# A change to a kernel

A Trainium2 kernel in raw Bass. Each change is traced through the code before it is run; then its result is given, and at the end why.

## The inputs

From the reference program:

~~~python
kernel_name = 'mk_xattn_ffn_d2_seqx_r2_418c9f'
~~~

The reference program's inputs, by name, type and shape:

~~~text
x: float32 [8, 100, 512]
ctx_1024: float32 [8, 722, 512]
L0_xattn_q_w: float32 [512, 512]
L0_xattn_q_b: float32 [512]
L0_xattn_k_w: float32 [512, 512]
L0_xattn_k_b: float32 [512]
L0_xattn_v_w: float32 [512, 512]
L0_xattn_v_b: float32 [512]
L0_xattn_o_w: float32 [512, 512]
L0_xattn_o_b: float32 [512]
L0_ffn_gamma: float32 [512]
L0_ffn_beta: float32 [512]
L0_ffn_Wg: float32 [8, 512]
L0_ffn_bg: float32 [8]
L0_ffn_W1: float32 [8, 2048, 512]
L0_ffn_b1: float32 [8, 2048]
L0_ffn_W2: float32 [8, 512, 2048]
L0_ffn_b2: float32 [8, 512]
L1_xattn_ln_g: float32 [512]
L1_xattn_ln_b: float32 [512]
L1_xattn_Wq: float32 [512, 1024]
L1_xattn_Wkv: float32 [512, 2048]
L1_xattn_Wm: float32 [512, 1024]
L1_xattn_Wo: float32 [1024, 512]
L1_xattn_bo: float32 [512]
L1_ffn_w_router: float32 [8, 512]
L1_ffn_w_gate: float32 [8, 1024, 512]
L1_ffn_w_up: float32 [8, 1024, 512]
L1_ffn_w_down: float32 [8, 512, 1024]
L1_ffn_ln_gamma: float32 [512]
L1_ffn_ln_beta: float32 [512]
~~~

## The kernel

This version passes the check below. Parts that the changes do not touch are left out, as marked.

~~~python
from contextlib import ExitStack
import numpy as np
import concourse.bass as bass
from concourse import mybir
F32 = mybir.dt.float32
F32R = mybir.dt.float32r
I32 = mybir.dt.int32
U32 = mybir.dt.uint32
ALU = mybir.AluOpType
ACT = mybir.ActivationFunctionType
AX = mybir.AxisListType.X
B, T, D, S = 8, 100, 512, 722
# ... lines 13 to 42 left out
        self.ps = ctx.enter_context(nc.psum_tensor("banks", [128, 8, 512], F32))
# ... lines 44 to 171 left out
def front(k, ahead0):
    nc, a, ps = k.nc, k.a, k.ps
# ... lines 174 to 176 left out
    with ExitStack() as c:
        w = dict(zip("vokq", ahead0.raw))
        qb, kb, vb = (k.sb(c, f"a0_{n}b", [128, DC]) for n in "qkv")
        ob = k.sb(c, "a0_ob", [T, D])
        wv, wo = zip(ahead0.hi, ahead0.lo)
# ... lines 182 to 198 left out
        y_hi, y_lo = (k.sb(c, f"a0_y_{part}", [128, DC, T], F32R) for part in ("hi", "lo"))
# ... lines 200 to 230 left out
        vd, vs = k.sem("a0_v_done"), k.sem("a0_v_ready")
# ... lines 232 to 242 left out
        raw_in = [k.sem(f"e0_raw_in{q}") for q in range(ahead0.LOADED)]
        e_hi, rows_in = k.sem("e0_hi_ahead"), k.sem("e0_rows_in")
# ... lines 245 to 249 left out
        with nc.Block() as block:
            @block.sync
            def _(sp):
# ... lines 253 to 299 left out
                for q in range(ahead0.LOADED):
# ... lines 301 to 308 left out
                    sp.dma_start(ahead0.raw[q][:], a[ahead0.names[q][0]][ahead0.names[q][1]]).then_inc(raw_in[q], 16)
# ... lines 310 to 312 left out
                sp.dma_start(ahead0.xs[:], k.rows[0][0:CAP, :].rearrange("(s p) d -> p s d", p=128)).then_inc(rows_in, 16)
                for q in range(ahead0.LOADED):
# ... lines 315 to 319 left out
            def _(pool):
# ... lines 321 to 375 left out
            def _(pe):
# ... lines 377 to 398 left out
                            o = 2 * T * (mo % 2)
                            mm = nc.tensor.matmul(ps[:, 6 + half, o:o + 2 * T],
                                                  w[which][:, cc, 128 * mo:128 * mo + 128], src[g % 2][:, cc, :],
                                                  start=cc == 0, stop=cc == DC - 1)
                    mm.then_inc(pj, 1)
                def scores(b):
                    g, i = b // 2, b % 2
                    pe.wait_ge(pjs, 4 * g + 4)
                    if b >= 1:
                        pe.wait_ge(ts, 4 * b)
                    if b >= 2:
                        pe.wait_ge(rx, b - 1)
                    if b == 0:
                        pe.wait_ge(rounded, 2)
                        pe.wait_ge(lbs, 1)
                    cut = slice(T * i, T * i + T)
                    for q in range(4):
                        nc.tensor.matmul(ps[0:T, q, 0:4 * T], ident_r[:], mask_r[:].rearrange("p f t -> p (f t)"),
                                         start=True, stop=False)
                    for f in range(4):
                        for q in range(4):
                            rows_ = slice(HD0 * q, HD0 * q + HD0)
                            mm = nc.tensor.matmul(ps[0:T, q, T * f:T * f + T], qT[g % 2][rows_, f, cut],
                                                  kT[g % 2][rows_, f, cut], start=False, stop=f == 3)
                    mm.then_inc(s, 1)
                def values(b):
                    g, i = b // 2, b % 2
                    if b == 0:
                        pe.wait_ge(wld, 1)
                    else:
                        pe.wait_ge(yn, b)
                    pe.wait_ge(cld, g + 1)
                    split_product(4, (ch[g % 2], cl[g % 2]), slice(T * i, T * i + T), wv).then_inc(vd, 1)
                def output(b):
                    if b == 0:
                        pe.wait_ge(wld, 2)
                        pe.wait_ge(obs, 1)
                    pe.wait_ge(yl, b + 1)
                    split_product(5, (y_hi, y_lo), slice(0, T), wo).then_inc(od, 1)
                def turn_probabilities(b):
                    for q in range(4):
                        pe.wait_ge(e, 4 * b + q + 1)
                        for f in range(4):
                            mm = nc.tensor.transpose(ps[0:T, q, T * f:T * f + T],
                                                     P[:, 4 * q + f, :], k.ident[0:T, 0:T])
                        mm.then_inc(t, 1)
                def attended(b):
                    pe.wait_ge(ts, 4 * b + 4)
                    pe.wait_ge(vs, b + 1)
                    if b >= 1:
                        pe.wait_ge(os_, b)
                    else:
                        pe.wait_ge(obs, 1)
                    for f in range(4):
                        for q in range(4):
                            h = 4 * f + q
                            nc.tensor.matmul(ps[HD0 * q:HD0 * q + HD0, 4, T * f:T * f + T],
                                             v[b % 2][:, HD0 * h:HD0 * h + HD0], PT[:, 4 * q + f, :],
                                             start=True, stop=True)
                    for f in range(4):
                        for q in range(4):
                            mm = nc.tensor.matmul(ps[HD0 * q:HD0 * q + HD0, 5, T * f:T * f + T],
                                                  ones[0:T, 0:HD0], PT[:, 4 * q + f, :], start=True, stop=True)
                    mm.then_inc(ya, 1)
                def route_turn(b):
                    pe.wait_ge(rn, b + 1)
                    pe.wait_ge(ts, 4 * min(b + 1, B - 1) + 1)
                    for cc in range(DC):
                        mm = nc.tensor.transpose(ps[:, 0, T * cc:T * cc + T], rows[:, b, 128 * cc:128 * cc + 128],
                                                 k.ident[0:T, 0:T])
                    mm.then_inc(rt, 1)
                def route_logits(b):
                    pe.wait_ge(rx, b + 1)
                    if b >= 1:
                        pe.wait_ge(rkc, b)
                    for cc in range(DC):
                        mm = nc.tensor.matmul(ps[0:T, 6, 0:E], rxT[:, cc, :], wgg[:, cc, :],
                                              start=cc == 0, stop=cc == DC - 1)
                    mm.then_inc(lg, 1)
                def route_rank(b):
# ... lines 479 to 484 stand in the diff
                project_half(0, "q", 0)
                project_half(0, "q", 1)
                pe.wait_ge(wgs, 1)
                for cc in range(DC):
                    mm = nc.tensor.matmul(ps[0:T, 3, 0:E], ones[:], wgb[:, cc, :], start=cc == 0, stop=cc == DC - 1)
                mm.then_inc(lbm, 1)
                pe.wait_ge(xts, 2)
                turn_x(2, 5)
                pe.wait_ge(pjs, 1)
                project_half(0, "k", 0)
                pe.wait_ge(pjs, 2)
                project_half(0, "k", 1)
                for b in range(B):
                    scores(b)
                    if block_at(b):
# ... lines 500 to 505 stand in the diff
                        pe.wait_ge(w_in["o"], 16)
                        pe.wait_ge(xts, 3)
                        for cc in range(DC):
                            mm = nc.tensor.matmul(ps[0:T, 5, :], vb_wide[:, cc, :], w["o"][:, cc, :],
                                                  start=cc == 0, stop=cc == DC - 1)
                        mm.then_inc(obm, 1)
                    if b >= 2:
                        if block_at(b):
                            pe.wait_ge(pjs, first_half(*block_at(b)) + 1)
                        route_logits(b - 2)
                    if b >= 1:
                        output(b - 1)
                    if b >= 2:
                        route_rank(b - 2)
                    if b + 3 < B:
                        pe.wait_ge(pjs, first_half(*block_at(b)))
                        turn_x(b + 3, 7)
                    turn_probabilities(b)
                    if block_at(b):
                        if b + 3 < B:
                            pe.wait_ge(xts, b + 4)
                        else:
                            pe.wait_ge(pjs, first_half(*block_at(b)))
                        project_half(*block_at(b), 1)
# ... lines 530 to 540 stand in the diff
                stats_own, own = Steps(dve, own_s), Steps(dve, own_r)
                def input_stats(b):
                    dve.wait_ge(x_in[b], 16)
                    stats_own.link(nc.vector.bn_stats(st[:, b, :], k.x[:, b, :]))
                    stats_own.link(nc.vector.bn_aggr(mv[:, b, :], st[:, b, :]))
                    nc.vector.tensor_scalar(rs[:, b:b + 1], mv[:, b, 1:2], EPS, None, ALU.add).then_inc(vin, 1)
                def normalise_rows(b):
                    dve.wait_ge(rin, b + 1)
                    if b >= 2:
                        dve.wait_ge(xt, b - 1)
                    nc.vector.tensor_scalar(xn[b % 2][:], k.x[:, b, :], mv[:, b, 0:1], rs[:, b:b + 1],
                                            ALU.subtract, ALU.mult).then_inc(xnr, 1)
                def projected(g, which, half):
                    if g == 0 and which == "q":
                        dve.wait_ge(qkb_in, 32)
                    dst, bias = (qT, qb) if which == "q" else (kT, kb)
                    if g >= 2:
                        dve.wait_ge(s, 2 * g - 2)
                    dve.wait_ge(pj, first_half(g, which) + half + 1)
                    m = slice(2 * half, 2 * half + 2)
                    nc.vector.tensor_tensor(dst[g % 2][:, m, :],
                                            ps[:, 6 + half, 0:4 * T].rearrange("p (m t) -> p m t", m=2),
                                            bc(bias[:, m], 2 * T), ALU.add).then_inc(pjs, 1)
                def context_low(g):
                    dve.wait_ge(chd, g + 1)
                    nc.vector.tensor_tensor(cl[g % 2][:], ctxT[g % 2][:], ch[g % 2][:].bitcast(F32), ALU.subtract)\
                        .then_inc(cld, 1)
                def weights_low(n, part, name):
                    dve.wait_ge(whd, n)
                    nc.vector.tensor_tensor(part[1][:], w[name][:], part[0][:].bitcast(F32), ALU.subtract)\
                        .then_inc(wld, 1)
                def highest(b):
                    dve.wait_ge(s, b + 1)
                    nc.vector.tensor_reduce(nmax[b % 2][:].rearrange("p (q f) -> p q f", f=4),
                                            ps[0:T, 0:4, 0:4 * T].rearrange("p q (f t) -> p q f t", f=4),
                                            AX, ALU.max, negate=True).then_inc(nm1, 1)
                    dve.wait_ge(nm1, b + 1)
                    if b >= 2:
                        dve.wait_ge(e, 4 * (b - 1))
                    nc.vector.tensor_scalar(nms[b % 2][:], nmax[b % 2][:], HD0 ** -0.5, None, ALU.mult).then_inc(nm, 1)
                def scaled(b):
                    dve.wait_ge(ya, b + 1)
                    nc.vector.reciprocal(rec[:].rearrange("p c t -> p (c t)"), ps[:, 5, 0:DC * T]).then_inc(yr, 1)
                    dve.wait_ge(yr, b + 1)
                    nc.vector.tensor_tensor(y[:].rearrange("p c t -> p (c t)"), ps[:, 4, 0:DC * T],
                                            rec[:].rearrange("p c t -> p (c t)"), ALU.mult).then_inc(yn, 1)
                    dve.wait_ge(yh, b + 1)
                    nc.vector.tensor_tensor(y_lo[:], y[:], y_hi[:].bitcast(F32), ALU.subtract).then_inc(yl, 1)
                def add_output(b):
                    xb = k.x[:, b, :]
                    dve.wait_ge(od, b + 1)
                    dve.wait_ge(obx, b + 1)
                    nc.vector.tensor_tensor(xb, xb, ps[0:T, 5, :], ALU.add).then_inc(os_, 1)
                    dve.wait_ge(os_, b + 1)
                    own.link(nc.vector.bn_stats(k.st[:, b, :], xb))
                    own.link(nc.vector.bn_aggr(rmv[:, b, :], k.st[:, b, :]))
                    own.note(nc.vector.tensor_scalar(rrs[:, b, 0:1], rmv[:, b, 1:2], 1.0 + EPS, EPS * EPS,
                                                     ALU.mult, ALU.add))
                    own.note(nc.vector.tensor_scalar(rrs[:, b, 1:2], rmv[:, b, 1:2], EPS, None, ALU.add))
                    own.settle()
                    dve.sem_inc(rva, 1)
                def route_rows(b):
                    dve.wait_ge(rstd, b + 1)
                    xb = k.x[:, b, :]
                    nc.vector.tensor_scalar(rows[:, b, 0:D], xb, rmv[:, b, 0:1], rrs[:, b, 0:1],
                                            ALU.subtract, ALU.mult).then_inc(rn, 1)
                    own.note(nc.vector.tensor_tensor(rnm[:, b:b + 1], rmv[:, b, 0:1], rrs[:, b, 1:2], ALU.mult))
                    own.link(nc.vector.tensor_scalar(rrs[:, b, 1:2], rrs[:, b, 1:2], 1.0, None, ALU.add))
                    dve.wait_ge(rn, b + 1)
                    nc.vector.tensor_scalar(xb, xb, rrs[:, b, 1:2], rnm[:, b:b + 1], ALU.mult, ALU.subtract)\
                        .then_inc(x_done, 1)
                    dve.wait_ge(x_done, b + 1)
                def route_best(b):
                    dve.wait_ge(lg, b + 1)
                    nc.vector.tensor_tensor(k.logits[:, b, :], ps[0:T, 6, 0:E], lbias[:], ALU.add).then_inc(lgc, 1)
                    dve.wait_ge(lgc, b + 1)
                    r.best_two(nc, own, b, k.logits[:, b, :], sel_r)
                def route_slot(b):
                    dve.wait_ge(rk, b + 1)
                    r.slots(nc, dve, own, b, ps[0:T, 6, 0:E], ps[0:T, 6, E:2 * E], rkc, slotted)
# ... lines 621 to 625 left out
                def expert_weights_low(i):
                    dve.wait_ge(e_hi, i + 1)
                    nc.vector.tensor_tensor(ahead0.lo[i], ahead0.raw[i][:], ahead0.hi[i].bitcast(F32), ALU.subtract)
# ... lines 629 to 644 left out
                weights_low(1, wv, "v")
# ... lines 646 to 650 left out
                for b in range(B):
# ... lines 652 to 664 left out
                    if b == 0:
                        dve.wait_ge(c_in, 32)
                        nc.vector.tensor_copy(vb_wide[:], bc(vb[:], T)).then_inc(vbw, 1)
                        weights_low(2, wo, "o")
# ... lines 669 to 695 left out
            def _(act):
# ... lines 697 to 740 left out
                def expert_weights_high(i):
# ... lines 742 to 746 left out
                    nc.scalar.copy(ahead0.hi[i], ahead0.raw[i][:]).then_inc(e_hi, 1)
# ... lines 748 to 754 left out
                weights_high(wv, "v")
                for b in range(B):
# ... lines 757 to 762 left out
                    if b == 0:
                        weights_high(wo, "o")
# ... lines 765 to 779 left out
def experts(k, layer, first, s1=None):
    nc, a, ps = k.nc, k.a, k.ps
    L = f"e{layer}_"
# ... lines 783 to 792 left out
    with ExitStack() as c:
        def parts(name, ready):
            return [[ready[n] if u == 0 and n < len(ready) else
                     k.sb(c, f"{L}{name}{u}_{n}", [128, 4, 512], F32R)[:] for n in range(CH)] for u in range(2)]
        READY = len(first.hi)
        raw, hi, lo = first.raw, parts("hi", first.hi), parts("lo", first.lo)
# ... lines 799 to 820 left out
        hi_done, lo_done = k.sem(L + "hi_done"), k.sem(L + "lo_done")
# ... lines 822 to 835 left out
        with nc.Block() as block:
            @block.sync
            def _(sp):
# ... lines 839 to 852 left out
                def load(j, e, chunks):
                    for g, i in chunks:
                        q = g * CH + i
                        src = a[ups[i] if i < OUT else f"wout{layer}"][bass.ds(e * FG + g, 1)]
                        sp.wait_ge(lo_done, Q * j + q + 1 + Q - RAW)
                        sp.dma_start(raw[q % RAW][:], src.rearrange("o p c f -> (o p) c f")).then_inc(w_in[q], 16)
                def expert(j):
                    return sp.value_load(k.table[0:1, bass.ds(j, 1)], min_val=0, max_val=E - 1)
                if first.xs is None:
                    rows(0)
                else:
                    sp.sem_inc(x_in, 16)
                if not gated:
                    sp.dma_start(gam[:], a["gam0"]).then_inc(c_in, 16)
                    sp.dma_start(bet[:], a["bet0"]).then_inc(c_in, 16)
                    sp.dma_start(b1[:], a["b1"]).then_inc(b1_in, 16)
                else:
                    sp.dma_start(lb[:], a["bet1"].partition_broadcast(T)).then_inc(lb_in, 16)
                n = sp.value_load(last, min_val=LEAST, max_val=PASSES)
                with sp.Fori(0, n) as j:
                    e = expert(j)
                    load(j, e, [(g, i) for g in range(1, FG) for i in range(CH) if (g, i) not in LATE])
                    if not gated:
                        sp.wait_ge(y_b, j * 2 + 1)
                        sp.dma_start(b2[:], a["b2"][bass.ds(e, 1), :].broadcast_to([128, D])).then_inc(b2_in, 16)
                    rows(j + 1)
                    load(j + 1, expert(j + 1), FIRST + LATE)
                if s1 is not None:
                    for n in range(s1.AHEAD):
                        sp.dma_start(s1.ahead(n), s1.chunk(a, n)).then_inc(ahead, 16)
                    sp.dma_start(s1.gam[:], a["ln_g"]).then_inc(ahead, 16)
                    sp.dma_start(s1.bet[:], a["ln_b"]).then_inc(ahead, 16)
                    sp.wait_ge(ahead, 64)
            @block.gpsimd
            def _(pool):
                pool.iota(dump[:], pattern=[[128, 2]], base=0, channel_multiplier=1,
                          allow_small_or_imprecise_dtypes=True).then_inc(made, 1)
                if gated:
                    pool.wait_ge(lb_in, 16)
                    for b in range(B):
                        pool.tensor_tensor(k.x[:, b, :], k.x[:, b, :], lb[:], ALU.add).then_inc(made, 1)
                    pool.wait_ge(made, 1 + B)
                n = pool.value_load(last, min_val=LEAST, max_val=PASSES)
                pool.sem_inc(y_free, 1)
                with pool.Fori(0, n) as j:
                    for s in range(2):
                        if not gated:
                            pool.wait_ge(y_b, j * 2 + s + 2)
                        elif s == 0:
                            pool.wait_ge(y_v, j + 2)
                        else:
                            pool.wait_ge(y_a, j + 2)
                        if s == 1:
                            pool.wait_ge(y_out, j * 32 + 16)
                        pool.sem_inc(issue, 1)
                        pool.indirect_dma_start(out=k.sums[layer][:, :],
                                                out_offset=bass.IndirectOffsetOnAxis(ap=dest[:, s:s + 1], axis=0),
                                                in_=y[:, s, :], in_offset=None, compute_op=ALU.add).then_inc(y_out, 16)
                    pool.wait_ge(y_out, j * 32 + 32)
                    pool.sem_inc(y_free, 1)
            @block.tensor
            def _(pe):
                n = pe.value_load(last, min_val=LEAST, max_val=PASSES)
                pe.sem_inc(t_done, 1)
                pe.sem_inc(up_done, USED)
                pe.sem_inc(out_done, USED)
                def turn(j):
                    pe.wait_ge(x_in, j * 16 + 16)
                    pe.wait_ge(xf_v, j + 1)
                    pe.wait_ge(xf_a, j + 1)
                    for s in range(2):
                        for cc in range(DC):
                            mm = nc.tensor.transpose(ps[:, 6 + s, 128 * cc:128 * cc + 128],
                                                     xs[:, s, 128 * cc:128 * cc + 128], k.ident[:])
                    mm.then_inc(t_done, 1)
                def second(q, s):
                    wh, wl = hi[q // 4 % 2][OUT], lo[q // 4 % 2][OUT]
                    cut = slice(128 * s, 128 * s + 128)
                    for t, (h, w) in enumerate(((hh, wh), (hh, wl), (hl, wh))):
                        mm = nc.tensor.matmul(ps[:, 4 + s, :], h[q % 4][:, cut], w[:, q % 4, :],
# ... lines 933 to 938 stand in the diff
                            g = kb // 4
                            if kb == 0:
                                pe.wait_ge(xl_done, j + 1 + 1)
                            pe.wait_ge(f_done, NB * j + kb + (3 if gated else 1))
                            cut = slice(128 * (kb % 4), 128 * (kb % 4) + 128)
                            for i in range(len(ups)):
                                if kb % 4 == 0:
                                    pe.wait_ge(lo_done, Q * j + Q + g * CH + i + 1)
                                bank = 2 * i + kb % 2 if gated else kb % 4
                                wh, wl = hi[g % 2][i], lo[g % 2][i]
                                terms = [(w, x, cc) for cc in range(DC) for w, x in ((wh, xh), (wh, xl), (wl, xh))]
                                for t, (w, x, cc) in enumerate(terms):
                                    mm = nc.tensor.matmul(ps[:, bank, 0:CAP], w[:, cc, cut], x[:, cc, :],
                                                          start=t == 0, stop=t == len(terms) - 1)
                            mm.then_inc(up_done, 1)
                        if kb == NB - 3:
                            turn(j + 1)
                        if LAG <= kb < NB + LAG - 2:
                            q = kb - LAG
                            if q == 0:
                                pe.wait_ge(y_v, j + 1)
                                pe.wait_ge(y_a, j + 1)
                            if q % 4 == 0:
                                pe.wait_ge(lo_done, Q * j + Q + (q // 4) * CH + OUT + 1)
                            pe.wait_ge(h_done, NB * j + q + 4 + 1)
                            for s in range(2):
                                mm = second(q, s)
                            mm.then_inc(out_done, 1)
                    for s in range(2):
                        for q in range(NB - 2, NB):
                            if s == 0:
                                pe.wait_ge(h_done, NB * j + q + 4 + 1)
                            mm = second(q, s)
                            if s == 1:
                                mm.then_inc(out_done, 1)
                        if s == 0:
                            mm.then_inc(out_half, 1)
            @block.vector
            def _(dve):
                n = dve.value_load(last, min_val=LEAST, max_val=PASSES)
                dve.sem_inc(xf_v, 1)
                dve.sem_inc(xl_done, 1)
                dve.sem_inc(lo_done, Q + READY)
                dve.sem_inc(h_done, 4)
                dve.sem_inc(y_v, 1)
                if gated:
                    dve.sem_inc(f_done, 4)
                else:
                    dve.sem_inc(y_b, 1)
                    dve.wait_ge(c_in, 32)
                own = Steps(dve, own_v)
                def labelled(j):
                    dve.wait_ge(t_done, j + 2)
                    nc.vector.tensor_copy(label[:], xs[:, :, D:W]).then_inc(label_v, 1)
                def low(j, g, i):
                    q = g * CH + i
                    dve.wait_ge(hi_done, Q * j + q + 1)
                    nc.vector.tensor_tensor(lo[g % 2][i], raw[q % RAW][:], hi[g % 2][i].bitcast(F32), ALU.subtract)\
                        .then_inc(lo_done, 1)
                def rows(j):
                    dve.wait_ge(t_done, j + 2)
                    dve.wait_ge(xl_done, j + 1)
                    if gated:
                        ins = nc.vector.tensor_copy(xf[:, :, 0:128], ps[:, 6, :].rearrange("p (c t) -> p c t", c=DC))
                    else:
                        for cc in range(DC):
                            ins = nc.vector.tensor_scalar(xf[:, cc, 0:128], ps[:, 6, 128 * cc:128 * cc + 128],
                                                          gam[:, cc:cc + 1], bet[:, cc:cc + 1], ALU.mult, ALU.add)
                    ins.then_inc(xf_v, 1)
                def rows_low(j):
                    dve.wait_ge(xh_done, j + 1)
                    nc.vector.tensor_tensor(xl[:], xf[:], xh[:].bitcast(F32), ALU.subtract).then_inc(xl_done, 1)
                rows(0)
                labelled(0)
                rows_low(0)
                for g, i in FIRST[READY:]:
                    low(0, g, i)
                for g, i in LATE:
                    low(0, g, i)
                dve.wait_ge(made, 1)
# ... lines 1019 to 1053 left out
            def _(act):
# ... lines 1055 to 1057 left out
                act.sem_inc(hi_done, READY)
# ... lines 1059 to 1063 left out
                def high(j, g, i):
# ... lines 1065 to 1067 left out
                    nc.scalar.copy(hi[g % 2][i], raw[q % RAW][:]).then_inc(hi_done, 1)
# ... lines 1069 to 1119 left out
def finish(k):
    nc, a = k.nc, k.a
    with ExitStack() as c:
# ... lines 1123 to 1133 left out
        with nc.Block() as block:
            @block.sync
            def _(sp):
# ... lines 1137 to 1145 left out
            def _(pool):
# ... lines 1147 to 1155 left out
            def _(dve):
# ... lines 1157 to 1183 left out
            def _(act):
# ... lines 1185 to 1190 left out
class Attention1:
    AHEAD = 2
    def __init__(self, k, ctx):
# ... lines 1194 to 1197 left out
        self.wo = k.sb(ctx, "a1_wo", [128, IC, D])
# ... lines 1199 to 1203 left out
    def ahead(self, n):
        return self.wo[:, 4 * n:4 * n + 4, :]
    @staticmethod
    def chunk(a, n):
        w, first = [(a["Wq"], 0), (a["Wkv"], 0), (a["Wkv"], INNER), (a["Wm"], 0)][n // 2]
        first += 512 * (n % 2)
        return w[:, first:first + 512].rearrange("(c p) n -> p c n", p=128)
def project(k, s1):
    nc, a, ps = k.nc, k.a, k.ps
    N = 4 * T
    with ExitStack() as c:
        CHUNKS = 8
        later = [k.sb(c, f"p_raw{n}", [128, DC, 512]) for n in range(4)]
        raw = [s1.ahead(n) if n < s1.AHEAD else later[n % 4][:] for n in range(CHUNKS)]
        hi = [k.sb(c, f"p_hi{u}", [128, DC, 512], F32R) for u in range(2)]
        lo = [k.sb(c, f"p_lo{u}", [128, DC, 512], F32R) for u in range(2)]
        xn = [k.sb(c, f"p_xn{u}", [T, D]) for u in range(2)]
        xf = k.sb(c, "p_xf", [128, DC, B * T])
        xh = k.sb(c, "p_xh", [128, DC, B * T], F32R)
        xl = k.sb(c, "p_xl", [128, DC, B * T], F32R)
        stage = [k.sb(c, f"p_stage{u}", [128, 4, 4, T]) for u in range(2)]
        vst = [k.sb(c, f"p_vst{u}", [T, 512]) for u in range(2)]
        scale = (HD1 ** -0.5, 1.0)
        mv = k.sb(c, "p_mv", [T, B, 2])
        rs = k.sb(c, "p_rs", [T, B])
        x_in = [k.sem(f"p_x_in{b}") for b in range(B)]
        va, ri, own_v = k.sem("p_variance"), k.sem("p_rstd"), k.sem("p_dve_own")
        xn_r, t_done = k.sem("p_xn_ready"), k.sem("p_transposed")
        xf_v, ctx_in = k.sem("p_xf_dve"), k.sem("p_ctx_in")
        xf_r, xh_r, xl_r = k.sem("p_xf"), k.sem("p_xh"), k.sem("p_xl")
        w_in = [k.sem(f"p_w_in{n}") for n in range(8)]
        hi_done, lo_done = k.sem("p_hi_done"), k.sem("p_lo_done")
        pj, st_a, st_v = k.sem("p_projected"), k.sem("p_staged_act"), k.sem("p_staged_dve")
        st_out, st_free = k.sem("p_stored"), k.sem("p_stage_free")
        v_st, v_out = [k.sem(f"p_v_staged{u}") for u in range(2)], [k.sem(f"p_v_stored{u}") for u in range(2)]
        def row_bank(b, cc):
            return 4 + 2 * (b % 2) + cc // 2
        def out_of(t, i, half):
            return t[4 * half:4 * half + 4, :, 4 * i:4 * i + 4, :].rearrange("b p m t -> p b (m t)")
        with nc.Block() as block:
            @block.sync
            def _(sp):
                sp.sem_inc(st_free, 2)
                for b in range(B):
                    sp.dma_start(k.x[:, b, :], k.sums[0][CAP + T * b:CAP + T * b + T, :]).then_inc(x_in[b], 16)
                for n in range(s1.AHEAD, CHUNKS):
                    if n >= s1.AHEAD + 4:
                        sp.wait_ge(lo_done, n - 3)
                    sp.dma_start(raw[n], s1.chunk(a, n)).then_inc(w_in[n], 16)
                for cc in range(2):
                    sp.dma_start(s1.craw[cc][:], a["ctxT"][0, 128 * cc:128 * cc + 128, :]).then_inc(ctx_in, 16)
                sp.wait_ge(ctx_in, 32)
            @block.gpsimd
            def _(pool):
                for n in range(0, B, 2):
                    root(k, pool, rs[:, n:n + 2], va, ri, n // 2 + 1)
                for t, n in ((s1.q, 0), (s1.kk, 1)):
                    for i in range(2):
                        for half in range(2):
                            g = 4 * n + 2 * i + half
                            pool.wait_ge(st_a, 2 * g + 2 + 2)
                            pool.wait_ge(st_v, 2 * g + 2 + 2)
                            pool.dma_start(out_of(t, i, half), stage[half][:].rearrange("p b m t -> p b (m t)"))\
                                .then_inc(st_out, 16)
                            pool.wait_ge(st_out, 16 * (g + 1))
                            pool.sem_inc(st_free, 1)
                for n in range(2):
                    for b in range(B):
                        u = b % 2
                        pool.wait_ge(v_st[u], 4 * n + b // 2 + 1)
                        pool.dma_start(s1.v[b][:, 512 * n:512 * n + 512], vst[u][:]).then_inc(v_out[u], 16)
                for u in range(2):
                    pool.wait_ge(v_out[u], 16 * B)
            @block.tensor
            def _(pe):
                pe.sem_inc(pj, 8)
                def turn(b):
                    pe.wait_ge(xn_r, b + 1)
                    if b >= 2:
                        pe.wait_ge(xf_r, b - 1)
                        pe.wait_ge(xf_v, b - 1)
                    for cc in range(DC):
# ... lines 1286 to 1293 stand in the diff
                        for half in range(2):
                            if t == 0 and i == 0:
                                pe.wait_ge(xl_r, 4 * half + 4)
                            for m in range(4):
                                job = 8 * i + 4 * half + m
                                pe.wait_ge(st_v if m % 2 else st_a, 8 * t + job // 2 + 1)
                                terms = [(w, x, cc) for cc in range(DC)
                                         for w, x in ((hi[i], xh), (hi[i], xl), (lo[i], xh))]
                                for n, (w, x, cc) in enumerate(terms):
                                    mm = nc.tensor.matmul(ps[:, m, 0:N], w[:, cc, 128 * m:128 * m + 128],
                                                          x[:, cc, N * half:N * half + N],
                                                          start=n == 0, stop=n == len(terms) - 1)
                                mm.then_inc(pj, 1)
                                if t == 0 and job < 3:
                                    turn(5 + job)
                for n in range(2):
                    pe.wait_ge(lo_done, 4 + n + 1)
                    for b in range(B):
                        if n == 0 and b < 4:
                            pe.wait_ge(st_v if b % 2 else st_a, 2 + 16 - 1 + b // 2)
                        else:
                            pe.wait_ge(v_st[b % 2], 4 * n + b // 2 - 1)
                        terms = [(x, w, cc) for cc in range(DC)
                                 for x, w in ((xh, hi[n]), (xh, lo[n]), (xl, hi[n]))]
                        for q, (x, w, cc) in enumerate(terms):
                            mm = nc.tensor.matmul(ps[0:T, b % 4, :], x[:, cc, T * b:T * b + T], w[:, cc, :],
                                                  start=q == 0, stop=q == len(terms) - 1)
                        mm.then_inc(pj, 1)
            def staged_v(eng, copy, u):
                def run(n):
                    for b in range(u, B, 2):
                        eng.wait_ge(pj, 8 + 32 + 8 * n + b + 1)
                        if 4 * n + b // 2 >= 1:
                            eng.wait_ge(v_out[u], 16 * (4 * n + b // 2))
                        copy(vst[u][:], ps[0:T, b % 4, :]).then_inc(v_st[u], 1)
                return run
            @block.vector
            def _(dve):
                own = Steps(dve, own_v)
                dve.sem_inc(st_v, 2)
                dve.wait_ge(st_free, 2)
                def low_of(n, dst, top):
                    dve.wait_ge(hi_done, n + 1)
                    nc.vector.tensor_tensor(dst, raw[n],
                                            top.bitcast(F32), ALU.subtract).then_inc(lo_done, 1)
                low_of(0, lo[0][:], hi[0][:])
                def statistics(n):
                    for b in (n, n + 1):
                        dve.wait_ge(x_in[b], 16)
                        own.note(nc.vector.bn_stats(k.st[:, b, :], k.x[:, b, :]))
                    own.settle()
                    for b in (n, n + 1):
                        own.note(nc.vector.bn_aggr(mv[:, b, :], k.st[:, b, :]))
                    own.settle()
                    both_norms(k, mv[:, n:n + 2], rs[:, n:n + 2]).then_inc(va, 1)
                statistics(0)
                statistics(2)
                def rows_low(b):
                    dve.wait_ge(xh_r, b + 1)
                    nc.vector.tensor_tensor(xl[:, :, T * b:T * b + T], xf[:, :, T * b:T * b + T],
                                            xh[:, :, T * b:T * b + T].bitcast(F32), ALU.subtract).then_inc(xl_r, 1)
                def rows_scaled(b):
                    dve.wait_ge(t_done, b + 1)
                    for cc in range(DC // 2, DC):
                        ins = nc.vector.tensor_scalar(xf[:, cc, T * b:T * b + T], ps[:, row_bank(b, cc), T * cc:T * cc + T],
                                                      s1.gam[:, cc:cc + 1], s1.bet[:, cc:cc + 1], ALU.mult, ALU.add)
                    ins.then_inc(xf_v, 1)
                for b in range(B):
                    if b in (1, 3):
                        statistics(b + 3)
                    dve.wait_ge(ri, b // 2 + 1)
                    if b >= 2:
                        dve.wait_ge(t_done, b - 1)
                    nc.vector.tensor_scalar(xn[b % 2][:], k.x[:, b, :], mv[:, b, 0:1], rs[:, b:b + 1],
                                            ALU.subtract, ALU.mult).then_inc(xn_r, 1)
                    if b >= 2:
                        rows_low(b - 2)
                    if b >= 1:
                        rows_scaled(b - 1)
                rows_low(B - 2)
                rows_scaled(B - 1)
                rows_low(B - 1)
                for t in range(2):
                    for i in range(2):
                        for half in range(2):
# ... lines 1379 to 1385 left out
                            if half == 0:
                                if i == 0:
                                    low_of(2 * t + 1, lo[1][:], hi[1][:])
                                else:
                                    low_of(2 * t + 2, lo[0][:], hi[0][:])
                run = staged_v(dve, nc.vector.tensor_copy, 1)
                low_of(5, lo[1][:], hi[1][:])
# ... lines 1393 to 1397 left out
            def _(act):
                act.sem_inc(st_a, 2)
                nc.scalar.copy(hi[0][:], raw[0]).then_inc(hi_done, 1)
# ... lines 1401 to 1409 left out
                def high(n, dst):
                    if n >= s1.AHEAD:
                        act.wait_ge(w_in[n], 16)
                    nc.scalar.copy(dst, raw[n]).then_inc(hi_done, 1)
                for t in range(2):
                    for i in range(2):
                        for half in range(2):
# ... lines 1417 to 1422 left out
                            if half == 0:
                                if i == 0:
                                    act.wait_ge(pj, 16 * t + 8)
                                    high(2 * t + 1, hi[1][:])
                                else:
                                    act.wait_ge(pj, 16 * t + 16)
                                    high(2 * t + 2, hi[0][:])
                run = staged_v(act, nc.scalar.copy, 0)
                act.wait_ge(pj, 8 + 32)
                high(5, hi[1][:])
# ... lines 1433 to 1436 left out
class FirstWeights:
    LOADED = 3
    def __init__(self, k, ctx, layer, parts=None):
        L = f"e{layer}_"
        self.names = [("w1", 0), ("wout0", 0), ("w1", 1)] if layer == 0 else [("wgate", 0), ("wup", 0), ("wout1", 0)]
        self.raw = [k.sb(ctx, f"{L}raw{q}", [128, 4, 512]) for q in range(4 if layer == 0 else 3)]
        if parts is None:
            parts = [[k.sb(ctx, f"{L}{p}0_{i}", [128, 4, 512], F32R)[:] for i in range(2)] for p in ("hi", "lo")]
        self.hi, self.lo = parts
        self.xs = k.sb(ctx, f"e{layer}_xs", [128, 2, W]) if layer == 0 else None
def attend(k, s1, ahead1):
    nc, a, ps = k.nc, k.a, k.ps
    HALF = [(0, 362), (362, S - 362)]
    WIDE = [(0, 512), (512, KEYS - 512)]
    QK_SLOTS, V_SLOTS, P_SLOTS = 2, 3, 3
# ... lines 1452 to 1456 left out
    with ExitStack() as c:
# ... lines 1458 to 1504 left out
        e_hi = k.sem("e1_hi_ahead")
# ... lines 1506 to 1515 left out
        with nc.Block() as block:
            @block.sync
            def _(sp):
# ... lines 1519 to 1544 left out
                sp.dma_start(s1.wo[:], a["Wo"].rearrange("(c p) n -> p c n", p=128)).then_inc(o_in, 16)
# ... lines 1546 to 1558 left out
            def _(pool):
# ... lines 1560 to 1602 left out
            def _(pe):
                def memory(p, b, u, m, half, first=False):
# ... lines 1605 to 1609 left out
                    start, wide = HALF[half]
                    for cc in range(DC):
# ... lines 1612 to 1614 left out
                        for t, (w, x) in enumerate(((s1.wm[0], ch[u]), (s1.wm[0], cl[u]), (s1.wm[1], ch[u]))):
                            mm = nc.tensor.matmul(ps[:, 6 + half, 0:wide], w[:, cc, cut], x[:, cc, start:start + wide],
# ... lines 1617 to 1635 left out
                def scores(p, b, m):
                    hi, lo = qk_hi[p % QK_SLOTS], qk_lo[p % QK_SLOTS]
# ... lines 1638 to 1640 left out
                    for f, (first, wide) in enumerate(WIDE):
                        for t, (x, y) in enumerate(((hi, hi), (hi, lo), (lo, hi))):
                            for two in range(2):
                                r = slice(HD1 * two, HD1 * two + HD1)
                                mm = nc.tensor.matmul(ps[0:T, 2 * two + f, 0:wide], x[r, 0:T],
                                                      y[r, T + first:T + first + wide], start=t == 0, stop=t == 2)
# ... lines 1647 to 1677 left out
                def output(b):
                    pe.wait_ge(ys, IC * (b + 1))
                    keys_copied(b + 1, OUTPUT_AT)
                    for j in range(IC):
                        mm = nc.tensor.matmul(ps[0:T, 7, :], yT[:, j, :], s1.wo[:, j, :],
# ... lines 1683 to 1754 left out
            def _(dve):
# ... lines 1756 to 1759 left out
                def keys(p, m):
                    dve.wait_ge(pj, 2 * p + 2)
                    start, wide = HALF[1]
                    nc.vector.tensor_copy(mem[p % QK_SLOTS][:, start:start + wide], ps[:, 7, 0:wide])\
# ... lines 1764 to 1822 left out
                def expert_weights_low(i):
                    dve.wait_ge(e_hi, i + 1)
                    nc.vector.tensor_tensor(ahead1.lo[i], ahead1.raw[i][:], ahead1.hi[i].bitcast(F32), ALU.subtract)
# ... lines 1826 to 1867 left out
            def _(act):
# ... lines 1869 to 1871 left out
                def keys(p, m):
                    act.wait_ge(pj, 2 * p + 1)
                    start, wide = HALF[0]
                    hi = qk_hi[p % QK_SLOTS]
                    nc.scalar.copy(hi[:, MEMORY + start:MEMORY + start + wide], ps[:, 6, 0:wide])
                    nc.scalar.copy(mem[p % QK_SLOTS][:, start:start + wide], ps[:, 6, 0:wide]).then_inc(k_a, 1)
                def keys_second(p):
                    s = p % QK_SLOTS
                    act.wait_ge(k_v, p + 1)
                    start, wide = HALF[1]
                    nc.scalar.copy(qk_hi[s][:, MEMORY + start:MEMORY + start + wide], mem[s][:, start:start + wide])\
# ... lines 1883 to 1911 left out
                def expert_weights_high(i):
                    act.wait_ge(raw_in[i], 16)
                    act.wait_ge(pj, 2 * PAIRS)
                    nc.scalar.copy(ahead1.hi[i], ahead1.raw[i][:]).then_inc(e_hi, 1)
# ... lines 1916 to 2004 left out
~~~

## The check

Each version is built for the chip and then run in the instruction-level simulator with its race detector on. The run must end, and the outputs must be finite and agree with the reference within bounds. A version can fail by a data race, a semaphore race, a deadlock, NaN or inf, wrong values, a read of memory that it has not written, or a refusal by the build. The simulator fills memory that was never written with NaN and refuses most reads of bytes that still belong to an earlier tile.

## Change 1, to the kernel above

~~~diff
--- before.py
+++ after.py
@@ -479,6 +479,9 @@
                     pe.wait_ge(sel_r, 2 * b + 1)
                     nc.tensor.matmul(ps[0:T, 6, 0:E], r.upper[:], r.sel[:], start=True, stop=True)
                     nc.tensor.matmul(ps[0:T, 6, E:2 * E], ones[0:T, :], r.sel[:], start=True, stop=True).then_inc(rk, 1)
+                def idle_products(n, wide):
+                    for _ in range(n):
+                        nc.tensor.matmul(ps[:, 7, :], wide[:, 0, 0:128], wide[:, 1, :], start=True, stop=True)
                 pe.wait_ge(made_more, 3)
                 turn_x(0, 4)
                 turn_x(1, 5)
@@ -500,6 +503,8 @@
                         pe.wait_ge(pjs, first_half(*block_at(b)) - 1)
                         after(pe, rkc, b - 2)
                         project_half(*block_at(b), 0)
+                    else:
+                        idle_products(6, wo[0])
                     values(b)
                     if b == 0:
                         pe.wait_ge(vbw, 1)
@@ -530,11 +535,16 @@
                     if b >= 1:
                         route_turn(b - 1)
                     attended(b)
+                idle_products(6, wo[0])
                 route_logits(B - 2)
+                idle_products(8, wo[0])
                 output(B - 1)
                 route_rank(B - 2)
+                pe.wait_ge(e_hi, 1)
+                idle_products(8, ahead0.hi[0])
                 route_turn(B - 1)
                 route_logits(B - 1)
+                idle_products(10, ahead0.hi[0])
                 route_rank(B - 1)
             @block.vector
             def _(dve):
@@ -933,6 +943,8 @@
                                               start=q == 0 and t == 0, stop=q == NB - 1 and t == 2)
                     return mm
                 turn(0)
+                for _ in range(14):
+                    nc.tensor.matmul(ps[:, 3, :], hi[0][0][:, 0, 0:128], hi[0][0][:, 1, :], start=True, stop=True)
                 with pe.Fori(0, n) as j:
                     for kb in range(NB + LAG - 2):
                         if kb < NB:
@@ -1286,8 +1298,14 @@
                         mm = nc.tensor.transpose(ps[:, row_bank(b, cc), T * cc:T * cc + T],
                                                  xn[b % 2][:, 128 * cc:128 * cc + 128], k.ident[0:T, 0:T])
                     mm.then_inc(t_done, 1)
+                def idle_products(n):
+                    for _ in range(n):
+                        nc.tensor.matmul(ps[:, 3, :], hi[0][:, 0, 0:128], hi[0][:, 1, :], start=True, stop=True)
+                pe.wait_ge(hi_done, 1)
+                idle_products(12)
                 for b in range(5):
                     turn(b)
+                    idle_products(5)
                 for t in range(2):
                     for i in range(2):
                         pe.wait_ge(lo_done, 2 * t + i + 1)
~~~

### Trace

1. The hunks in order.
 - front, PE: defines `idle_products(n, wide)`, matmuls into `ps[:, 7, :]` reading `wide[:, 0, 0:128]` and `wide[:, 1, :]`.
 - front loop: `else: idle_products(6, wo[0])` where `block_at(b)` is false.
 - front tail: products on `wo[0]` before and after `route_logits(B - 2)`, a new `pe.wait_ge(e_hi, 1)`, then products on `ahead0.hi[0]`.
 - experts, PE: 14 products into bank 3 reading `hi[0][0]`, between `turn(0)` and the Fori.
 - project, PE: `pe.wait_ge(hi_done, 1)`, 12 products into bank 3 reading `hi[0]`, and 5 more after each of the five turns.

2. Operand legality. Stationary is [128 partitions, 128], moving is [128, 512], both F32R, and the output is 512 fp32 in one bank. `[128, 4, 512]` is the shape of `ahead0.hi`, of the experts' `hi` and, with DC = 512/128 = 4, of project's `hi`. The PSUM page allows one 2 KiB bank per matmul, which these fill exactly. Each has `start=True, stop=True`, so no earlier bits or unwritten sums are added. PE in, PSUM out: legal.

3. For which b is `block_at(b)` false? The definition is left out, but the waits pin it. `scores(b)` waits `pjs >= 4 * g + 4`. The four halves of group 0 are projected before the loop. Each trip projects at most one block of two halves. Groups 1 to 3 need six blocks. `scores(2)` needs pjs 8, so trips 0 and 1 must both have a block. `scores(4)` needs 12, so trips 2 and 3 do too. `scores(6)` needs 16, so 4 and 5 do. Otherwise the passing version would hang. All 16 halves are then spent, and the else branch runs for b = 6 and 7 only.

4. Is bank 7 free at b = 6? Its writers were `project_half(..., 1)` and `turn_x(b + 3, 7)`. The last turn there is x 7 at b = 4. In that trip `pe.wait_ge(xts, b + 4)`, that is 8, precedes the second half. The last half into bank 7 is at b = 5, read by DVE's `projected` with `.then_inc(pjs, 1)`. `scores(6)` waits pjs 16, and the idle products stand after it on PE. Every printed read of bank 7 has ended by then. In the tail, `route_logits` and `route_rank` use bank 6, `output` bank 5, `route_turn` bank 0, `scores` 0 to 3, `attended` 4 and 5. No other engine has a printed reason to touch bank 7 again, so no collision of bank and quadrant follows.

5. Is `wo[0]` written at b = 6? `wo` is `(ahead0.hi[1], ahead0.lo[1])`. ACT's `weights_high(wo, "o")` runs at b = 0, and DVE's `weights_low(2, wo, "o")` waits whd 2, then raises wld. PE's `output(0)`, met in trip 1, has `pe.wait_ge(wld, 2)`. So ACT's write is ordered before the reads by way of DVE.

6. Can `wo[0]` be overwritten too early? `expert_weights_high(1)` writes the same bytes. It must already wait for `output(B - 1)`, since that product reads `wo`. All products on `wo[0]` are issued before `output(B - 1)`. The TensorE page says MATMULs complete in program order, so the `od` increment of the last output covers them. The guard itself is in left-out lines, but any guard sufficient for `output(B - 1)` is sufficient here.

7. Products on `ahead0.hi[0]`. These bytes were `wv[0]`; ACT rewrites them with `nc.scalar.copy(ahead0.hi[i], ...).then_inc(e_hi, 1)`. DVE's `expert_weights_low(i)` waits `e_hi, i + 1`, so ACT increments in order i = 0, 1. e_hi at 1 therefore means `hi[0]` is written. DVE only reads it afterwards. No second write in this function is visible. The wait has one source of increments, so no other increment can meet it.

8. Could `pe.wait_ge(e_hi, 1)` close a cycle? It stands before `route_turn(B - 1)`, `route_logits(B - 1)` and `route_rank(B - 1)`. Copy 0 needs the load `raw_in[0]` and the end of `values(7)`, and `values(7)` is issued in trip 7, before the wait. The old content of raw[0] is Wv, whose last printed use is in the weight splitting. A cycle appears only if ACT places copy 0 after work that needs `rt` or `lg` of batch 7, or if SP places the raw load behind such work. SP's printed order puts the raw loads before the `ahead0.xs` load, which needs the finished rows. ACT's call sites are left out. The data needs point to an early place: between od 8 and rn 8 there is DVE and square-root work, with nothing of route_turn needed by the copy. This stays the one point that the text does not close.

9. Does the wait starve its own antecedents? `output(B - 1)` and `route_rank(B - 2)` are issued before it, so od 8 and rk 7 do not depend on it. If copy 0 follows y_hi of batch 7 on ACT, that needs yn 8 from `attended(7)`, also already issued. Either place works.

10. experts. `hi[0][0]` is `first.hi[0]`, written in the previous block. The first real product waits `lo_done >= Q + 1`, met by `dve.sem_inc(lo_done, Q + READY)` alone, so the block boundary must already order the bytes; the idle reads rest on that same boundary. Overwriting: layer 0 has two chunks per g, so the first new copy is into `hi[1][0]`; layer 1 has three, so it is `hi[0][2]`. `hi[0][0]` comes back at g = 2 in layer 0 and at g = 0 of the next pass in layer 1; either copy must wait for products of kb 0..3, behind the idle ones on PE.

11. Bank 3 in experts. `turn(0)` fills banks 6 and 7, `second` uses 4 and 5. Ungated bank 3 is first written at kb = 3, gated `2 * i + kb % 2` gives 3 at i = 1, kb = 1. Their readers need those products' result, announced by up_done after the idle matmuls. Those matmuls precede the Fori and are not repeated, so no later trip meets them.

12. project. ACT's first work after `sem_inc` is `nc.scalar.copy(hi[0][:], raw[0]).then_inc(hi_done, 1)`, with no wait on PE, so the new wait ends. Its raw[0] comes from `s1.ahead(0)`, loaded before this block. `hi[0]` is next written by `high(2, ...)` after `act.wait_ge(pj, 16)`: pj starts at 8, and the eight jobs of t = 0, i = 0 come after all 37 idle matmuls.

13. Bank 3 in project. `row_bank` gives b = 0: 4, 5; b = 1: 6, 7; b = 4: 4, 5, never 3. The first real use is m = 3, job 3, whose reader needs pj 12. The turns called later, x 5 to 7, carry no idle products. PE rewrites bank 3 with start in order, so nothing stale is added.

14. Weighing. Values are untouched, since every idle result is overwritten or abandoned. The riskiest access is the read of `ahead0.hi[0]`, ordered by `pe.wait_ge(e_hi, 1)`; its remaining risk is a deadlock through ACT's hidden order, which the dependencies make unlikely. Bank 7 is closed by `pe.wait_ge(pjs, 4 * g + 4)`. The forecast is a pass.

Verdict before the run: it passes the check (chance of passing: 86 in 100).

### Result

The version passed the check. It also gave the right result on a Trainium2 chip.

## Why change 1 passed

A near version failed with a data race:

~~~text
RaceCondition: Single-core race (core 0)
READ(e0_hi0_0) without proper synchronization with prior op WRITE(e0_hi0_0) which is Activation instruction #218, but this READ is only synchronized with Activation instructions through #213.
Prior Instruction I-2670 : ACT TensorCopy wait:S[a0_v_done]>=8 out=[dt.float32r@e0_hi0_0_set:[[2048, 128], [1, 2048]]] in=[dt.float32@e0_raw0_set:[[2048, 128], [1, 2048]]]  update:S[e0_hi_ahead]++1
[cut]
~~~

From that version to this one:

~~~diff
--- before.py
+++ after.py
@@ -480,7 +480,7 @@
                     nc.tensor.matmul(ps[0:T, 6, 0:E], r.upper[:], r.sel[:], start=True, stop=True)
                     nc.tensor.matmul(ps[0:T, 6, E:2 * E], ones[0:T, :], r.sel[:], start=True, stop=True).then_inc(rk, 1)
-                def idle_products(n):
+                def idle_products(n, wide):
                     for _ in range(n):
-                        nc.tensor.matmul(ps[:, 7, :], wv[0][:, 0, 0:128], wv[0][:, 1, :], start=True, stop=True)
+                        nc.tensor.matmul(ps[:, 7, :], wide[:, 0, 0:128], wide[:, 1, :], start=True, stop=True)
                 pe.wait_ge(made_more, 3)
                 turn_x(0, 4)
@@ -505,5 +505,5 @@
                         project_half(*block_at(b), 0)
                     else:
-                        idle_products(6)
+                        idle_products(6, wo[0])
                     values(b)
                     if b == 0:
@@ -536,13 +536,14 @@
                         route_turn(b - 1)
                     attended(b)
-                idle_products(6)
+                idle_products(6, wo[0])
                 route_logits(B - 2)
-                idle_products(8)
+                idle_products(8, wo[0])
                 output(B - 1)
                 route_rank(B - 2)
-                idle_products(8)
+                pe.wait_ge(e_hi, 1)
+                idle_products(8, ahead0.hi[0])
                 route_turn(B - 1)
                 route_logits(B - 1)
-                idle_products(10)
+                idle_products(10, ahead0.hi[0])
                 route_rank(B - 1)
             @block.vector
~~~

The delicate bytes are `ahead0.hi[0]`, which are also `wv[0]` (`wv, wo = zip(ahead0.hi, ahead0.lo)`). The near version read `wv[0]` in every idle product of `front`. Its message names the ACT copy into `e0_hi0_0`, which waits for `a0_v_done` >= 8, the increment of `values(7)`. From then on ACT may overwrite those bytes, while PE still had idle products reading them after `attended(7)`, with PE ordered only through ACT instruction #213, not #218. Which of those products was caught is not printed.

This version closes it in two ways. Up to `output(B - 1)` the products read `wo[0]`, that is `ahead0.hi[1]`, still needed by `output(B - 1)` itself, so a guard that protects that output also covers the earlier reads; the guard itself is in left-out lines. Afterwards `pe.wait_ge(e_hi, 1)` stands before the products on `ahead0.hi[0]`, and `e_hi` is raised by that very copy.

The rule, from the message and the code: a read must be ordered against the other engine's write, here by a semaphore. The simulator and the chip run both passed.

The trace in hindsight. The forecast was right. Steps 6 and 7 decided it: all products on `wo[0]` precede `output(B - 1)`, and `e_hi` at 1 means `hi[0]` is rewritten. Step 8 derived that copy 0 needs `values(7)`; the message confirms it with `a0_v_done` >= 8. Its open doubt, whether ACT places that copy behind work needing `route_turn(B - 1)`, is settled by the pass: no cycle exists. Steps 6, 8 and 10 rested on left-out lines: the guard of `expert_weights_high(1)`, ACT's call sites, and the guard on rewriting `hi[0][0]` in experts.

To carry over. When filler matmuls borrow a weight buffer as operand, find the last real use whose semaphore frees that buffer for rewriting, and either place every filler read before that use or wait on the rewrite's own semaphore.
